# A change to a kernel

A Trainium2 kernel in raw Bass. Each change is traced through the code before it is run; then its result is given, and at the end why.

## The inputs

From the reference program:

~~~python
kernel_name = 'mk_decoder_postln_d2_seqx_r8_67c031'
~~~

The reference program's inputs, by name, type and shape:

~~~text
x: float32 [16, 128, 128]
ctx_768: float32 [16, 128, 96]
L0_attn_w_qkv: float32 [128, 384]
L0_attn_b_qkv: float32 [384]
L0_attn_w_out: float32 [128, 128]
L0_attn_b_out: float32 [128]
L0_xattn_Wv: float32 [64, 128]
L0_xattn_bv: float32 [64]
L0_xattn_Wt: float32 [64, 96]
L0_xattn_bt: float32 [64]
L0_ffn_gate_W: float32 [128, 8]
L0_ffn_gate_b: float32 [8]
L0_ffn_W1: float32 [8, 128, 256]
L0_ffn_b1: float32 [8, 256]
L0_ffn_W2: float32 [8, 256, 128]
L0_ffn_b2: float32 [8, 128]
L0_ffn_ln_gamma: float32 [128]
L0_ffn_ln_beta: float32 [128]
L1_attn_Wq: float32 [128, 128]
L1_attn_Wk: float32 [128, 128]
L1_attn_Wv: float32 [128, 128]
L1_attn_Wo: float32 [128, 128]
L1_xattn_wq: float32 [128, 128]
L1_xattn_bq: float32 [128]
L1_xattn_wk: float32 [96, 128]
L1_xattn_bk: float32 [128]
L1_xattn_wv: float32 [96, 128]
L1_xattn_bv: float32 [128]
L1_xattn_wo: float32 [128, 128]
L1_xattn_bo: float32 [128]
L1_ffn_gate: float32 [128, 16]
L1_ffn_W1: float32 [16, 128, 256]
L1_ffn_b1: float32 [16, 256]
L1_ffn_W2: float32 [16, 256, 128]
L1_ffn_b2: float32 [16, 128]
~~~

## The kernel

This version passes the check below. Parts that the changes do not touch are left out, as marked.

~~~python
import numpy as np
import concourse.bass as bass
from concourse import mybir
from contextlib import ExitStack
B, T, C, H = 16, 128, 128, 16
D = C // H
CTX = 96
XH = 64
# ... lines 9 to 14 stand in the diff
LN_EPS = 1e-5
COS_EPS = 1e-8
NORM_FLOOR = 1e-30
# ... lines 18 to 23 stand in the diff
def need(eng, sem, value):
    if isinstance(value, int) and value <= 0:
        return
# ... lines 27 to 33 stand in the diff
            return ctx.enter_context(nc.sbuf_tensor(name, shape, dt))
# ... lines 35 to 41 stand in the diff
        ident_r = sb("ident_r", [128, 128], F32R)
# ... lines 43 to 46 left out
        ones = sb("ones", [128, 128])
        sum_halves = sb("sum_halves", [128, 128])
        minus_half = sb("minus_half", [128, GB, 2])
        ln_eps = sb("ln_eps", [128, GB])
# ... lines 51 to 56 left out
        w_out0 = sb("w_out0", [128, C])
        bo0 = sb("bo0", [128, C])
# ... lines 59 to 65 stand in the diff
        btx = sb("btx", [128, 1])
# ... lines 67 to 72 left out
        bv1 = sb("bv1", [128, C])
# ... lines 74 to 88 stand in the diff
        cs = sb("cs", [128, 2, CTX])
        xT = sb("xT", [128, 2, 128])
        cT = sb("cT", [CTX, 2, 128])
        qg = sb("qg", [128, 2, UN, 128])
# ... lines 93 to 97 left out
        probs = sb("probs", [128, 4, HU, 128])
# ... lines 99 to 105 left out
        xb = sb("xb", [128, 2, C])
        y = sb("y", [128, 2, C])
        st = sb("st", [128, 2, 6])
        mv = sb("mv", [128, 2, 2])
        ve = sb("ve", [128, 2, 1])
        rs = sb("rs", [128, 2, 1])
        xgT = qg[:].rearrange("p h b c -> p h (b c)")
# ... lines 113 to 119 stand in the diff
        cosw = w1_raw[:, 5120:6144].rearrange("p (h b c) -> p h b c", h=2, b=GB)
        nrm = sb("nrm", [128, 2, GB, 2])
        rn = sb("rn", [128, 2, GB, 2])
        gst = sb("gst", [128, 2, GB, 6])
        gmv = sb("gmv", [128, 2, GB, 2])
        gve = sb("gve", [128, 2, GB])
        grs = sb("grs", [128, 2, GB])
# ... lines 127 to 131 left out
        left, hot, coef1, coef2 = (choice[:, k] for k in range(4))
        sm = sb("sm", [128, B])
        sm2 = sb("sm2", [128, B])
        g1 = sb("g1", [128, B])
# ... lines 136 to 138 left out
        cpT = w1_raw[:, 4096:4608].rearrange("p (b c) -> p b c", b=GB)
# ... lines 140 to 145 stand in the diff
        s_w1 = sem("s_w1")
# ... lines 147 to 159 stand in the diff
        FRONT = 16 * (len(front_sp) + len(front_act))
        first_sp = [(causal[:], a["causal"]), (bv0[:], rows(a["L0_attn_b_qkv"][2 * C:3 * C])),
                    (w_out0[:], a["L0_attn_w_out"])]
        first_act = [(sel[:], a["sel"]), (bq0[:], column(a["L0_attn_b_qkv"][0:C])),
                     (bk0[:], column(a["L0_attn_b_qkv"][C:2 * C])), (bo0[:], rows(a["L0_attn_b_out"]))]
# ... lines 165 to 173 stand in the diff
                   (raw[0:2 * E0, 6, :], a["L0_ffn_b1"].rearrange("e (k h) -> (e k) h", k=2)),
                   (raw[0:2 * E1, 7, :], a["L1_ffn_b1"].rearrange("e (k h) -> (e k) h", k=2)),
                   (ctx_all[:].rearrange("p (b c) -> p b c", b=B), a["ctx_768"].rearrange("b p c -> p b c")),
# ... lines 177 to 191 stand in the diff
            def __init__(self, wq, wk, wv, wo, bq, bk, bv, bo, causal, cross):
                self.wq, self.wk, self.wv, self.wo, self.bq = wq, wk, wv, wo, bq
                self.bk, self.bv, self.bo, self.causal, self.cross = bk, bv, bo, causal, cross
        class Attention:
            def __init__(self, name, layers, before):
# ... lines 197 to 250 left out
        class Round:
            def __init__(self, name, gates, first, w2, b1, b2, coef, kind):
# ... lines 253 to 265 left out
                self.boost_lo = sem(name + "_boost_lo") if kind == "boost" else None
                self.boostTs = sem(name + "_boostTs") if kind == "boost" else None
                self.tail = sem(name + "_tail") if kind != "boost" else None
                self.mv = sem(name + "_mv") if kind != "boost" else None
# ... lines 270 to 275 stand in the diff
        boosting = Round("r0", gates0, 0, w2_0, b1_0, b2_0, coef1, "boost")
        fusing = Round("r1", gates0, 0, w2_0, b1_0, b2_0, coef2, "fuse")
        later = Attention("a1", [Layer(wT[:, 2, :], wT[:, 3, :], wT[:, 4, :], wT[:, 5, :],
# ... lines 279 to 286 stand in the diff
            for l in range(len(p.layers)):
# ... lines 288 to 290 left out
                last = l + 1 == len(p.layers)
# ... lines 292 to 299 left out
        def groups(eng, step):
            step(0)
            with eng.Fori(1, NG, 1) as i:
                step(i)
# ... lines 304 to 391 left out
        TURNED = ((XH, C), (XH, CTX), (C, C), (C, C), (C, C), (C, C), (2 * E0, 128), (2 * E1, 128))
        def turned(k):
            rows, cols = TURNED[k]
            return bank[k // 4][0:cols, (k % 4) * 128:(k % 4) * 128 + rows]
        def turn_weights(pe):
            pe.wait_ge(s_late, LATE)
            pe.wait_ge(first.exp, UN * B)
            for k, (rows, cols) in enumerate(TURNED):
                last = nc.tensor.transpose(turned(k), raw[0:rows, k, 0:cols], ident[0:rows, 0:rows])
# ... lines 401 to 408 stand in the diff
        def attention_act(act, p):
            if p.before:
                act.wait_ge(*p.before)
            def step(i, par, l):
# ... lines 413 to 460 left out
        def attention_dve(dve, p, tail=None):
# ... lines 462 to 464 left out
            def step(i, par, l):
                n = 1 - par
                for g in range(UN):
# ... lines 468 to 482 left out
                    if g == 0 and real(i - 2, p.n):
# ... lines 484 to 487 left out
                        nc.vector.reduce_sum(heads, parts.rearrange("p h k d -> p h d k"), AX).then_inc(p.o_norm, 1)
                        dve.wait_ge(p.o_norm, 2 * i - 3)
                        nc.vector.tensor_tensor(heads, heads, rden[:, par, :].unsqueeze(2).broadcast_to([128, H, D]),
                                                ALU.mult).then_inc(p.o_norm, 1)
# ... lines 492 to 498 stand in the diff
                        dve.wait_ge(p.qkv, i + 2)
# ... lines 500 to 503 left out
                    if g == 2 and real(i + 1, p.n):
                        layer, _ = place(p, i + 1, l)
# ... lines 506 to 528 left out
        def attention_pool(pool, p, norms=None):
            if p.before:
                pool.wait_ge(*p.before)
            def step(i, par, l):
# ... lines 533 to 536 left out
                if real(i + 2, p.n):
                    layer, b = place(p, i + 2, l)
                    if layer is not p.layers[0]:
                        pool.wait_ge(p.x, i + 3 - B)
# ... lines 541 to 549 stand in the diff
                                            ALU.subtract).then_inc(s_split, 1)
# ... lines 551 to 557 stand in the diff
                    need(pool, p.pv, 4 * i)
                    for side in range(2):
                        ins = nc.gpsimd.tensor_tensor(padded(1 - par, side, 0), by_side(v_f32[:, 1 - par, :], side),
# ... lines 561 to 576 left out
                if norms and isinstance(i, int) and i == 3:
                    pool.wait_ge(fusing.x, NG)
            sequences(pool, p, step)
# ... lines 580 to 586 stand in the diff
                for h in range(2):
                    pe.wait_ge(x, n if i + h >= 2 else n - B + GB * (i + h + 1))
# ... lines 589 to 591 left out
                    for b in range(GB):
                        last = nc.tensor.transpose(bank[4 * h + 1][0:CTX, cols(b)],
# ... lines 594 to 663 left out
            def weights(i):
                for h in range(2):
                    act.wait_ge(p.R, i + h + 1)
                    for b in range(GB):
                        ins = nc.scalar.activation(cosw[:, h, b, :], bank[4 * h + 2][:, cols(b)], ACT.Copy,
                                                   scale=rn[:, h, b, 0:1])
                    ins.then_inc(p.weights, 1)
            def keep(i):
                for h in range(2):
                    act.wait_ge(p.T1, i + h + 1)
                    need(act, p.logits, i + h - 1)
                    need(act, p.low, i + h - 1)
                    nc.scalar.activation(x1T[:, h, :], bank[4 * h + 3][:], ACT.Copy).then_inc(p.x1T, 1)
                for h in range(2):
                    nc.scalar.activation(in_hi[:, bass.ts(i + h, GB * 128)], bank[4 * h + 3][:],
                                         ACT.Copy).then_inc(p.kept, 1)
# ... lines 680 to 827 left out
                def up(e):
                    k = i * n + e
                    need(pe, p.h, 2 * (k - 1))
                    group = bass.ts(i, GB * 128)
                    for c in range(2):
                        at = (p.first + e) * FH + c * 128
                        dst = bank[2 * (e % 2) + c][:]
                        nc.tensor.matmul(dst, w1_hi[:, at:at + 128], in_hi[:, group], start=True, stop=False)
                        nc.tensor.matmul(dst, w1_lo[:, at:at + 128], in_hi[:, group], start=False, stop=False)
                        nc.tensor.matmul(dst, w1_hi[:, at:at + 128], in_lo[:, group],
                                         start=False, stop=True).then_inc(p.up, 1)
                def down(e):
                    k = i * n + e
                    pe.wait_ge(p.h, 2 * (k + 1))
                    need(pe, p.acc, k - 1)
                    for b in range(GB):
                        for c in range(2):
                            last = nc.tensor.matmul(bank[4 + e % 2][:, cols(b)], hid[:, e % 2, c, cols(b)],
                                                    p.w2[:, e, c, :], start=(c == 0), stop=(c == 1))
                    last.then_inc(p.down, 1)
# ... lines 848 to 901 left out
        def experts_dve(dve, p):
# ... lines 903 to 913 left out
            def normalise(dst, src, m):
                dve.wait_ge(p.rstd, 2 * m)
                for b in range(GB):
                    ins = nc.vector.tensor_scalar(dst[:, b, :], src[:, b, :], gmv[:, 0, b, 0:1],
                                                  grs[:, 0, b:b + 1], ALU.subtract, ALU.mult)
                return ins
# ... lines 920 to 926 stand in the diff
                        nc.vector.scalar_tensor_tensor(
                            total[:], eo_all[:, bass.ts(i, GB * C)].rearrange("p (a b) -> p a b", a=GB), 0.5, kept,
                            ALU.mult, ALU.add).then_inc(p.boost, 1)
# ... lines 930 to 999 left out
        def experts_pool(pool, p):
# ... lines 1001 to 1018 left out
            def step(i):
                need(pool, p.cT, i)
                flat = p.coef[:].rearrange("p a b -> p (a b)")[:, bass.ts(i, GB * E1)]
                nc.gpsimd.tensor_copy(cpad[:, :, 0:n],
                                      flat.rearrange("p (a b) -> p a b", a=GB)[:, :, 0:n]).then_inc(p.padded, 1)
                if real(i - 1, NG):
                    norms(i - 1)
                    if p.kind == "boost":
                        low_boosted(i - 1)
                elif p.kind == "fuse":
                    low_boosted(NG - 1)
                else:
                    pool.wait_ge(p.gates.chain, p.gates.chained[1])
            groups(pool, step)
# ... lines 1033 to 1038 stand in the diff
            for dst, src in front_sp:
                sp.dma_start(dst, src).then_inc(s_front, 16)
            for dst, src in first_sp:
                sp.dma_start(dst, src).then_inc(s_first, 16)
            for dst, src in tokens_sp:
                sp.dma_start(dst, src).then_inc(s_tokens, 16)
# ... lines 1045 to 1055 stand in the diff
            attention_pe(pe, first)
            pe.wait_ge(s_wT, 1)
            gates_pe(pe, gates0)
# ... lines 1059 to 1066 stand in the diff
                act.dma_start(dst, src).then_inc(s_front, 16)
            for dst, src in first_act:
                act.dma_start(dst, src).then_inc(s_first, 16)
            for dst, src in w1_act:
                act.dma_start(dst, src).then_inc(s_w1, 16)
            attention_act(act, first)
            gates_act(act, gates0)
# ... lines 1074 to 1089 stand in the diff
            nc.vector.memset(cpad[:], 0.0)
# ... lines 1091 to 1104 left out
            nc.vector.memset(sm2[:], 0.0).then_inc(s_const, 1)
            attention_dve(dve, first)
            dve.wait_ge(s_late, LATE)
# ... lines 1108 to 1115 stand in the diff
            attention_pool(pool, first)
            pool.wait_ge(s_late, LATE)
# ... lines 1118 to 1130 stand in the diff
    h = p // D
# ... lines 1132 to 1134 left out
    return {
        "ident": np.eye(128, dtype=np.float32),
        "causal": np.where(p[:, None] >= p[None, :], 0.0, -BIG).astype(np.float32),
# ... lines 1138 to 1143 stand in the diff
    from concourse.bass_utils import run_bass_kernel_spmd as _run
    nc = _bacc.Bacc("TRN2", target_bir_lowering=False, num_devices=1)
    arrays, aps = {}, {}
    given = {name: np.ascontiguousarray(inputs[name]) for name in _INS}
    for name, v in {**given, **constants()}.items():
# ... lines 1149 to 1154 stand in the diff
~~~

## The check

Each version is built for the chip and then run in the instruction-level simulator with its race detector on. The run must end, and the outputs must be finite and agree with the reference within bounds. A version can fail by a data race, a semaphore race, a deadlock, NaN or inf, wrong values, a read of memory that it has not written, or a refusal by the build. The simulator fills memory that was never written with NaN and refuses most reads of bytes that still belong to an earlier tile.

## Change 1, to the kernel above

~~~diff
--- before.py
+++ after.py
@@ -9,6 +9,13 @@
 FH = 256
 E0, E1 = 8, 16
 GB = 4
+XS = 132
+TOP = 3
+SLOT = 128
+NT = B * TOP + E1 - 1
+QUADS = (NT + 3) // 4
+PACK = 2 * FH + 2 + C
+ROUND = 8388608.0
 NG = B // GB
 HU = 4
 UN = H // HU
@@ -18,6 +25,8 @@
 BIG = 1e30
 F32 = mybir.dt.float32
 F32R = mybir.dt.float32r
+BF16 = mybir.dt.bfloat16
+I32 = mybir.dt.int32
 ALU = mybir.AluOpType
 ACT = mybir.ActivationFunctionType
 AX = mybir.AxisListType.X
@@ -27,7 +36,7 @@
     eng.wait_ge(sem, value)
 def real(b, n):
     return not isinstance(b, int) or 0 <= b < n
-def decoder(nc, a, out):
+def decoder(nc, a, out, slot_x, slot_y):
     ctx = ExitStack()
     with ctx:
         def sb(name, shape, dt=F32):
@@ -35,7 +44,7 @@
         def sem(name):
             return ctx.enter_context(nc.semaphore(name))
         bank = [ctx.enter_context(nc.psum_tensor(f"bank{n}", [128, 512], F32)) for n in range(8)]
-        x_all = sb("x_all", [128, B * C])
+        x_all = sb("x_all", [128, B * XS])
         ctx_all = sb("ctx_all", [128, B * CTX])
         ident = sb("ident", [128, 128])
         causal = sb("causal", [128, 128])
@@ -59,7 +68,6 @@
         raw = sb("raw", [128, 8, 128])
         wT = sb("wT", [128, 8, 128])
         b1_0 = wT[:, 6, 0:2 * E0]
-        b1_1 = wT[:, 7, 0:2 * E1]
         wv_cos = sb("wv_cos", [128, 128])
         wt_cos = sb("wt_cos", [CTX, 128])
         bvx = sb("bvx", [128, 1])
@@ -74,15 +82,14 @@
         bo1 = sb("bo1", [128, C])
         gate_w0 = sb("gate_w0", [128, 128])
         gate_b0 = sb("gate_b0", [128, E0])
-        gate_w1 = sb("gate_w1", [128, 128])
+        gate_w1 = sb("gate_w1", [128, E1])
         gamma = sb("gamma", [128, C])
         beta = sb("beta", [128, C])
-        w1_hi = sb("w1_hi", [128, (E0 + E1) * FH], F32R)
-        w1_lo = sb("w1_lo", [128, (E0 + E1) * FH], F32R)
+        w1_parts = sb("w1_parts", [128, 2 * E0 * FH], F32R)
+        w1_hi, w1_lo = (w1_parts[:, k * E0 * FH:(k + 1) * E0 * FH] for k in range(2))
         w2_0 = sb("w2_0", [128, E0, 2, C])
-        w2_1 = sb("w2_1", [128, E1, 2, C])
+        pack = sb("pack", [128, E1, PACK])
         b2_0 = sb("b2_0", [128, C])
-        b2_1 = sb("b2_1", [128, C])
         rank0 = sb("rank0", [128, E0])
         rank1 = sb("rank1", [128, E1])
         xs = sb("xs", [128, 2, C])
@@ -113,7 +120,7 @@
         x1T = sb("x1T", [128, 2, GB * 128])
         cgT = kj[0:CTX].rearrange("p h b c -> p h (b c)")
         yg = sb("yg", [128, 2, GB, C])
-        w1_raw = sb("w1_raw", [128, (E0 + E1) * FH])
+        w1_raw = sb("w1_raw", [128, 6144])
         cosine_T = w1_raw[:, 0:4096].rearrange("p (k h c) -> p k h c", k=4, h=2)
         vT, tT, sq = (cosine_T[:, k] for k in range(3))
         diag = w1_raw[:, 4096:5120].rearrange("p (h b c) -> p h b c", h=2, b=GB)
@@ -140,6 +147,53 @@
         total = w1_raw[:, 2560:3072].rearrange("p (b c) -> p b c", b=GB)
         norm1 = raw[:, 0:4, :]
         xo = raw[:, 4:8, :]
+        x_pay = x_all[:].rearrange("p (b c) -> p b c", b=B)[:, :, C:XS]
+        tokens3 = sb("tokens3", [128, B])
+        earlier = sb("earlier", [128, 128], BF16)
+        ones_bf = sb("ones_bf", [128, 128], BF16)
+        earlier_f = sb("earlier_f", [128, 128])
+        tri_e = sb("tri_e", [128, E1 * E1])
+        slot_id = sb("slot_id", [128, 4 * QUADS])
+        tile_at = sb("tile_at", [128, 4 * QUADS])
+        picked = sb("picked", [128, TOP, (B + 1) * E1], BF16)
+        at_most = sb("at_most", [128, TOP, B])
+        left_a = w1_raw[:, 0:256].rearrange("p (b e) -> p b e", e=E1)
+        left_b = w1_raw[:, 256:512].rearrange("p (b e) -> p b e", e=E1)
+        keyed = w1_raw[:, 512:768].rearrange("p (b e) -> p b e", e=E1)
+        soft = w1_raw[:, 768:1024].rearrange("p (b e) -> p b e", e=E1)
+        placed_at = w1_raw[:, 1024:1280].rearrange("p (b e) -> p b e", e=E1)
+        placed_by = w1_raw[:, 1280:2048].rearrange("p (k b e) -> p k b e", k=TOP, e=E1)
+        reach = w1_raw[:, 2048:3072].rearrange("p (t e) -> p t e", e=E1)
+        tri_by = w1_raw[:, 3072:3328].rearrange("p (o e) -> p o e", e=E1)
+        best_rank = sb("best_rank", [128, B])
+        tiles_of = sb("tiles_of", [128, E1])
+        starts = sb("starts", [128, E1])
+        ends = sb("ends", [128, E1])
+        slot_f = sb("slot_f", [128, TOP, B])
+        slot_i = sb("slot_i", [128, TOP, B], I32)
+        owner_f = sb("owner_f", [128, 4 * QUADS])
+        owner_i = sb("owner_i", [128, 4 * QUADS], I32)
+        peak = sb("peak", [128, TOP, B])
+        gate = sb("gate", [128, TOP, B])
+        soft_sum = sb("soft_sum", [128, B])
+        soft_rec = sb("soft_rec", [128, B])
+        keptT = w1_raw[:, 3328:5376]
+        xq = w2_0[:].rearrange("p e k c -> p (e k c)")[:, 0:12 * XS].rearrange("p (n j c) -> p n j c", n=3, j=4)
+        xqT = x1T[:].rearrange("p h (b c) -> p h b c", b=4)
+        flat = probs[:].rearrange("p a b c -> p (a b c)")
+        wq_buf = flat[:, 0:4 * (FH + 2)].rearrange("p (n c) -> p n c", n=4)
+        hidT = flat[:, 4 * (FH + 2):4 * (FH + 2) + 4 * SLOT].rearrange("p (n c s) -> p n c s", n=2, c=2)
+        eo = qg[:, 0]
+        eq_a = sb("eq_a", [128, 4])
+        eq_b = sb("eq_b", [128, 4])
+        row_i = sb("row_i", [128, 2, 4], I32)
+        yt = w1_raw[:, 0:2 * GB * TOP * C].rearrange("p (n b k c) -> p n b k c", n=2, b=GB, k=TOP)
+        zt = w1_raw[:, 3328:3328 + 2 * GB * C].rearrange("p (n b c) -> p n b c", n=2, b=GB)
+        tt = w1_raw[:, 4352:4352 + 2 * GB * C].rearrange("p (n b c) -> p n b c", n=2, b=GB)
+        shift = sb("shift", [128, 2, GB])
+        minus_mu = sb("minus_mu", [128, 2, GB])
+        minus_one = sb("minus_one", [128, GB])
+        zo = raw[:].rearrange("p (h b) c -> p h b c", h=2)
         s_front = sem("s_front")
         s_first = sem("s_first")
         s_tokens = sem("s_tokens")
@@ -147,13 +201,15 @@
         s_split = sem("s_split")
         s_late = sem("s_late")
         s_const = sem("s_const")
+        s_pack = sem("s_pack")
+        s_fill = sem("s_fill")
         s_rawT = sem("s_rawT")
         s_wT = sem("s_wT")
         def column(v):
             return v.rearrange("(c o) -> c o", o=1)
         def rows(v):
             return v.partition_broadcast(128)
-        x_view = x_all[:].rearrange("p (b c) -> p b c", b=B)
+        x_view = x_all[:].rearrange("p (b c) -> p b c", b=B)[:, :, 0:C]
         x_rows = a["x"].rearrange("b p c -> p b c")
         front_sp = [(x_view[:, 0:GB], x_rows[:, 0:GB]), (ident[:], a["ident"])]
         front_act = [(w_qkv[:], a["L0_attn_w_qkv"])]
@@ -165,9 +221,8 @@
         FIRST = 16 * (len(first_sp) + len(first_act))
         tokens_sp = [(x_view[:, g:g + GB], x_rows[:, g:g + GB]) for g in range(GB, B, GB)]
         TOKENS = 16 * len(tokens_sp)
-        w1_view = w1_raw[:].rearrange("p (e h) -> p e h", e=E0 + E1)
-        w1_act = [(w1_view[:, 0:E0], a["L0_ffn_W1"].rearrange("e c h -> c e h")),
-                  (w1_view[:, E0:E0 + E1], a["L1_ffn_W1"].rearrange("e c h -> c e h"))]
+        w1_view = w1_raw[:, 0:E0 * FH].rearrange("p (e h) -> p e h", e=E0)
+        w1_act = [(w1_view, a["L0_ffn_W1"].rearrange("e c h -> c e h"))]
         late_sp = [(raw[0:XH, 0, :], a["L0_xattn_Wv"]), (raw[0:XH, 1, 0:CTX], a["L0_xattn_Wt"]),
                    (raw[:, 2, :], a["L1_attn_Wq"]), (raw[:, 3, :], a["L1_attn_Wk"]),
                    (raw[:, 4, :], a["L1_attn_Wv"]), (raw[:, 5, :], a["L1_attn_Wo"]),
@@ -177,15 +232,25 @@
                    (bvx[0:XH], column(a["L0_xattn_bv"])),
                    (btx[0:XH], column(a["L0_xattn_bt"])), (btx[XH:128], column(a["L0_xattn_bt"])),
                    (gate_w0[:, 0:E0], a["L0_ffn_gate_W"]), (gate_b0[:], rows(a["L0_ffn_gate_b"])),
-                   (rank0[:], rows(a["rank0"])), (gate_w1[:, 0:E1], a["L1_ffn_gate"]), (rank1[:], rows(a["rank1"])),
-                   (b2_0[0:E0, :], a["L0_ffn_b2"]), (b2_1[0:E1, :], a["L1_ffn_b2"]),
+                   (rank0[:], rows(a["rank0"])), (gate_w1[:], a["L1_ffn_gate"]), (rank1[:], rows(a["rank1"])),
+                   (b2_0[0:E0, :], a["L0_ffn_b2"]),
                    (gamma[:], rows(a["L0_ffn_ln_gamma"])), (beta[:], rows(a["L0_ffn_ln_beta"])),
                    (wqx[:], a["L1_xattn_wq"]), (wkx[:], a["L1_xattn_wk"]),
                    (wvx[:], a["L1_xattn_wv"]), (wox[:], a["L1_xattn_wo"]),
                    (bq1[:], column(a["L1_xattn_bq"])), (bk1[:], column(a["L1_xattn_bk"])),
                    (bv1[:], rows(a["L1_xattn_bv"])), (bo1[:], rows(a["L1_xattn_bo"])),
                    (w2_0[:], a["L0_ffn_W2"].rearrange("e (k h) c -> h e k c", k=2)),
-                   (w2_1[:], a["L1_ffn_W2"].rearrange("e (k h) c -> h e k c", k=2))]
+                   (earlier_f[:], a["before"]), (tri_e[:], rows(a["tri_e"])),
+                   (slot_id[:], a["slot_id"]), (tile_at[:], rows(a["tile_at"])),
+                   (tokens3[:], a["tokens3"])]
+        pack_sp = [(pack[:, :, 0:FH], a["L1_ffn_W1"].rearrange("e c h -> c e h")),
+                   (pack[:, :, FH:FH + C], a["L1_ffn_W2"][:, 0:128].rearrange("e h c -> h e c")),
+                   (pack[:, :, FH + C:2 * FH], a["L1_ffn_W2"][:, 128:256].rearrange("e h c -> h e c")),
+                   (pack[:, :, 2 * FH + 2:PACK], rows(a["L1_ffn_b2"]))]
+        PACKED = 16 * len(pack_sp)
+        fills_sp = [(slot_x.rearrange("(t p) c -> t p c", p=SLOT),
+                     a["empty"].rearrange("(o p) c -> o p c", o=1).broadcast_to([4 * QUADS, SLOT, XS]))]
+        FILLED = 16 * len(fills_sp)
         LATE = 16 * len(late_sp)
         CONSTS = 14
         class Layer:
@@ -270,6 +335,41 @@
                 self.rstd = sem(name + "_rstd") if kind != "boost" else None
                 self.x = sem(name + "_x") if kind != "boost" else None
                 self.out = sem(name + "_out") if kind == "mix" else None
+        class Sparse:
+            def __init__(self, name, before):
+                self.x, self.n, self.y = before.x, before.n, before.y
+                for_ = name + "_"
+                self.turned = sem(for_ + "turned")
+                self.kept = sem(for_ + "kept")
+                self.logits = sem(for_ + "logits")
+                self.chain = sem(for_ + "chain")
+                self.left = sem(for_ + "left")
+                self.picked = sem(for_ + "picked")
+                self.soft = sem(for_ + "soft")
+                self.prefix = sem(for_ + "prefix")
+                self.placed = sem(for_ + "placed")
+                self.owners = sem(for_ + "owners")
+                self.gated = sem(for_ + "gated")
+                self.sent = sem(for_ + "sent")
+                self.quad = [sem(for_ + f"quad{k}") for k in range(3)]
+                self.quadT = sem(for_ + "quadT")
+                self.quadTs = sem(for_ + "quadTs")
+                self.row = sem(for_ + "row")
+                self.w = sem(for_ + "w")
+                self.up = sem(for_ + "up")
+                self.h = sem(for_ + "h")
+                self.down = sem(for_ + "down")
+                self.eo = sem(for_ + "eo")
+                self.back = [sem(for_ + f"back{k}") for k in range(4)]
+                self.rows = [sem(for_ + f"rows{k}") for k in range(2)]
+                self.z = sem(for_ + "z")
+                self.zx = sem(for_ + "zx")
+                self.sum = sem(for_ + "sum")
+                self.mv = sem(for_ + "mv")
+                self.rstd = sem(for_ + "rstd")
+                self.done = sem(for_ + "done")
+                self.out = [sem(for_ + f"out{k}") for k in range(2)]
+                self.links = 0
         first = Attention("a0", [Layer(w_qkv[:, 0:C], w_qkv[:, C:2 * C], w_qkv[:, 2 * C:3 * C], w_out0[:],
                                        bq0, bk0, bv0, bo0, True, False)], None)
         gates0 = Gates("g0", E0, gate_w0, gate_b0, rank0, True, first)
@@ -279,8 +379,7 @@
                                        zero_col, zero_col, zero_row, zero_row, True, False),
                                  Layer(wqx[:], wkx[:], wvx[:], wox[:], bq1, bk1, bv1, bo1, False, True)],
                           (fusing.total, NG))
-        gates1 = Gates("g1", E1, gate_w1, None, rank1, False, later)
-        mixing = Round("r2", gates1, E0, w2_1, b1_1, b2_1, coef1, "mix")
+        routed = Sparse("s1", later)
         def sequences(eng, p, step):
             for i in range(-2, 4):
                 step(i, i % 2, 0)
@@ -401,8 +500,12 @@
             last.then_inc(s_rawT, 1)
         def keep_weights(act):
             act.wait_ge(s_rawT, 1)
-            for k, (rows, cols) in enumerate(TURNED):
+            for k, (rows, cols) in reversed(list(enumerate(TURNED))):
                 places = {0: [wv_cos[:, 0:XH]], 1: [wt_cos[:, 0:XH], wt_cos[:, XH:128]]}
+                if k == 7:
+                    nc.scalar.activation(pack[:, :, 2 * FH:2 * FH + 2],
+                                         turned(k).rearrange("p (e c) -> p e c", c=2), ACT.Copy)
+                    continue
                 for dst in places.get(k, [wT[0:cols, k, 0:rows]]):
                     last = nc.scalar.activation(dst, turned(k), ACT.Copy)
             last.then_inc(s_wT, 1)
@@ -492,7 +595,7 @@
                     if g == 1 and real(i - 3, p.n):
                         dve.wait_ge(p.rstd, 2 * i - 4)
                         _, b = place(p, i - 3, l)
-                        nc.vector.tensor_scalar(x_all[:, bass.ts(b, C)], y[:, n, :], mv[:, n, 0:1],
+                        nc.vector.tensor_scalar(x_all[:, bass.ds(b * XS, C)], y[:, n, :], mv[:, n, 0:1],
                                                 rs[:, n, :], ALU.subtract, ALU.mult).then_inc(p.x, 1)
                     if g == 1 and real(i + 1, p.n):
                         layer, _ = place(p, i + 1, l)
@@ -541,9 +644,9 @@
                     need(pool, p.turned, i + 1)
                     if layer.cross:
                         nc.gpsimd.tensor_copy(cs[:, par, :], ctx_all[:, bass.ts(b, CTX)])
-                    nc.gpsimd.tensor_copy(xs[:, par, :], x_all[:, bass.ts(b, C)]).then_inc(p.copied, 1)
+                    nc.gpsimd.tensor_copy(xs[:, par, :], x_all[:, bass.ds(b * XS, C)]).then_inc(p.copied, 1)
                 if p is first and real(i, p.n):
-                    part = bass.ts(i, (E0 + E1) * FH // B)
+                    part = bass.ts(i, E0 * FH // B)
                     nc.gpsimd.tensor_copy(w1_hi[:, part], w1_raw[:, part]).then_inc(s_split, 1)
                     pool.wait_ge(s_split, 2 * i + 1)
                     nc.gpsimd.tensor_tensor(w1_lo[:, part], w1_raw[:, part], w1_hi[:, part],
@@ -551,7 +654,7 @@
                 if real(i - 2, p.n):
                     need(pool, p.y, i - 3)
                     layer, b = place(p, i - 2, l)
-                    nc.gpsimd.tensor_tensor(xb[:, par, :], x_all[:, bass.ts(b, C)], layer.bo[:],
+                    nc.gpsimd.tensor_tensor(xb[:, par, :], x_all[:, bass.ds(b * XS, C)], layer.bo[:],
                                             ALU.add).then_inc(p.res, 1)
                 if real(i + 1, p.n):
                     pool.wait_ge(p.v, i + 2)
@@ -580,7 +683,7 @@
         def cols(b):
             return slice(b * 128, (b + 1) * 128)
         def tokens(i):
-            return x_all[:, bass.ts(i, GB * C)].rearrange("p (a b) -> p a b", a=GB)
+            return x_all[:, bass.ds(i * (GB * XS), GB * XS)].rearrange("p (a b) -> p a b", a=GB)[:, :, 0:C]
         def gates_pe(pe, p):
             x, n = p.before
             def front(i):
@@ -920,7 +1023,7 @@
             def every(t):
                 return t[:].unsqueeze(1).broadcast_to([128, GB, C])
             def tail(i, part):
-                kept = x_all[:, bass.ts(i, GB * C)].rearrange("p (a b) -> p a b", a=GB)
+                kept = x_all[:, bass.ds(i * (GB * XS), GB * XS)].rearrange("p (a b) -> p a b", a=GB)[:, :, 0:C]
                 if p.kind == "boost":
                     if part == 0:
                         need(dve, p.boostT, i)
@@ -1033,6 +1136,295 @@
             if p.kind == "fuse":
                 return norms
             norms(NG - 1)
+        def quad_tiles(q):
+            return range(4 * q, min(4 * q + 4, NT))
+        def route_pe(pe, p):
+            for i in range(NG):
+                pe.wait_ge(p.x, p.n - B + GB * (i + 1))
+                for b in range(GB):
+                    last = nc.tensor.transpose(bank[i][:, cols(b)], tokens(i)[:, b, :], ident[:])
+                last.then_inc(p.turned, 1)
+            for i in range(NG):
+                pe.wait_ge(p.kept, i + 1)
+                for b in range(GB):
+                    at = (GB * i + b) * E1
+                    last = nc.tensor.matmul(bank[4][:, at:at + E1], keptT[:, bass.ts(GB * i + b, 128)], gate_w1[:],
+                                            start=True, stop=True)
+                last.then_inc(p.logits, 1)
+            for k in range(TOP):
+                pe.wait_ge(p.picked, k + 1)
+                nc.tensor.matmul(bank[5][:, 0:(B + 1) * E1], earlier[:], picked[:, k, :], start=(k == 0), stop=False)
+                for d in range(1, B + 1):
+                    last = nc.tensor.matmul(bank[5][:, d * E1:(B + 1) * E1], ones_bf[:],
+                                            picked[:, k, 0:(B + 1 - d) * E1], start=False,
+                                            stop=(k == TOP - 1 and d == B))
+                last.then_inc(p.prefix, 1)
+        def route_act(act, p):
+            for i in range(NG):
+                act.wait_ge(p.turned, i + 1)
+                nc.scalar.activation(keptT[:, bass.ts(i, GB * 128)], bank[i][:], ACT.Copy).then_inc(p.kept, 1)
+            act.wait_ge(p.left, 2)
+            nc.scalar.activation(soft[:], left_a[:], ACT.Exp).then_inc(p.soft, 1)
+            act.wait_ge(p.picked, TOP)
+            nc.scalar.activation(gate[:], peak[:], ACT.Exp).then_inc(p.soft, 1)
+        def route_dve(dve, p):
+            def chained(ins):
+                p.links += 1
+                ins.then_inc(p.chain, 1)
+                dve.wait_ge(p.chain, p.links)
+            def each(t):
+                return t.unsqueeze(2).broadcast_to([128, B, E1])
+            nc.vector.tensor_copy(x_pay[:, :, 0], tokens3[:])
+            nc.vector.memset(x_pay[:, :, 3], 0.0)
+            nc.vector.tensor_copy(earlier[:], earlier_f[:]).then_inc(p.left, 1)
+            dve.wait_ge(p.logits, NG)
+            ranks = rank1[:].unsqueeze(1).broadcast_to([128, B, E1])
+            logits = bank[4][:, 0:B * E1].rearrange("p (b e) -> p b e", e=E1)
+            chained(nc.vector.reduce_max(best_rank[:], logits, AX))
+            nc.vector.tensor_tensor(left_a, logits, each(best_rank[:]), ALU.subtract).then_inc(p.left, 1)
+            dve.wait_ge(p.left, 2)
+            left = left_a
+            for k in range(TOP):
+                hot = picked[:, k, 0:B * E1].rearrange("p (b e) -> p b e", e=E1)
+                if k == 0:
+                    chained(nc.vector.scalar_tensor_tensor(keyed, left, 0.0, ranks, ALU.is_equal, ALU.mult))
+                else:
+                    chained(nc.vector.reduce_max(peak[:, k, :], left, AX))
+                    chained(nc.vector.tensor_tensor(keyed, left, each(peak[:, k, :]), ALU.is_equal))
+                    chained(nc.vector.tensor_tensor(keyed, keyed, ranks, ALU.mult))
+                chained(nc.vector.reduce_max(best_rank[:], keyed, AX))
+                nc.vector.tensor_tensor(hot, keyed, each(best_rank[:]), ALU.is_equal).then_inc(p.picked, 1)
+                dve.wait_ge(p.picked, k + 1)
+                if k + 1 < TOP:
+                    chained(nc.vector.scalar_tensor_tensor(left_b, hot, -BIG, left, ALU.mult, ALU.add))
+                    left = left_b
+            dve.wait_ge(p.prefix, TOP)
+            ahead = bank[5][:, 0:B * E1].rearrange("p (b e) -> p b e", e=E1)
+            chained(nc.vector.tensor_scalar(tiles_of[:], bank[5][:, B * E1:(B + 1) * E1], SLOT / 2 - 0.5, 1.0 / SLOT,
+                                            ALU.add, ALU.mult))
+            chained(nc.vector.tensor_scalar(tiles_of[:], tiles_of[:], ROUND, ROUND, ALU.add, ALU.subtract))
+            chained(nc.vector.tensor_tensor(tri_by, tri_e[:].rearrange("p (o e) -> p o e", e=E1),
+                                            tiles_of[:].unsqueeze(1).broadcast_to([128, E1, E1]), ALU.mult))
+            chained(nc.vector.reduce_sum(starts[:], tri_by, AX))
+            chained(nc.vector.tensor_tensor(placed_at, ahead, starts[:].unsqueeze(1).broadcast_to([128, B, E1]),
+                                            ALU.add))
+            every = picked[:, :, 0:B * E1].rearrange("p k (b e) -> p k b e", e=E1)
+            for k in range(TOP):
+                chained(nc.vector.tensor_tensor(placed_by[:, k], every[:, k], placed_at, ALU.mult))
+            chained(nc.vector.reduce_sum(slot_f[:].rearrange("p k b -> p (k b)"),
+                                         placed_by.rearrange("p k b e -> p (k b) e"), AX))
+            nc.vector.tensor_copy(x_pay[:, :, 1], slot_f[:, 0, :]).then_inc(p.placed, 1)
+            nc.vector.tensor_copy(x_pay[:, :, 2], slot_f[:, 2, :]).then_inc(p.placed, 1)
+            nc.vector.tensor_copy(slot_i[:], slot_f[:]).then_inc(p.placed, 1)
+            chained(nc.vector.scalar_tensor_tensor(ends[:], tiles_of[:], float(SLOT), starts[:], ALU.mult, ALU.add))
+            chained(nc.vector.tensor_tensor(reach[0:1], tile_at[0:1, :].unsqueeze(2).broadcast_to([1, 4 * QUADS, E1]),
+                                            ends[0:1, :].unsqueeze(1).broadcast_to([1, 4 * QUADS, E1]), ALU.is_ge))
+            chained(nc.vector.reduce_sum(owner_f[0:1, :], reach[0:1], AX))
+            nc.vector.tensor_scalar(owner_i[0:1, :], owner_f[0:1, :], float(E1 - 1), float(PACK),
+                                    ALU.min, ALU.mult).then_inc(p.owners, 1)
+            dve.wait_ge(p.soft, 2)
+            chained(nc.vector.reduce_sum(soft_sum[:], soft, AX))
+            chained(nc.vector.reciprocal(soft_rec[:], soft_sum[:]))
+            chained(nc.vector.tensor_tensor(gate[:], gate[:], soft_rec[:].unsqueeze(1).broadcast_to([128, TOP, B]),
+                                            ALU.mult))
+            chained(nc.vector.reduce_sum(soft_sum[:], gate[:].rearrange("p k b -> p b k"), AX))
+            chained(nc.vector.tensor_scalar(soft_sum[:], soft_sum[:], 1e-12, None, ALU.max))
+            chained(nc.vector.reciprocal(soft_rec[:], soft_sum[:]))
+            nc.vector.tensor_tensor(gate[:], gate[:], soft_rec[:].unsqueeze(1).broadcast_to([128, TOP, B]),
+                                    ALU.mult).then_inc(p.gated, 1)
+        def owners(kind, q):
+            _, at = nc.values_load_multi_w_load_instructions(owner_i[0:1, 4 * q:4 * q + 4], engines=[kind],
+                                                             min_val=0, max_val=(E1 - 1) * PACK)
+            return at
+        packed = pack[:].rearrange("p e c -> p (e c)")
+        def tiles_pe(pe, p):
+            pe.wait_ge(s_pack, PACKED)
+            pe.wait_ge(p.owners, 1)
+            def turn_quad(q):
+                pe.wait_ge(p.quad[q % 3], 16 * (q // 3 + 1))
+                need(pe, p.quadTs, q - 1)
+                for j in range(4):
+                    last = nc.tensor.transpose(bank[q % 2][:, cols(j)], xq[:, q % 3, j, 0:C], ident[:])
+                last.then_inc(p.quadT, 1)
+            def up(t):
+                pe.wait_ge(p.w, t + 1)
+                need(pe, p.h, t - 1)
+                for c in range(2):
+                    last = nc.tensor.matmul(bank[2 + t % 2][:, cols(c)], wq_buf[:, t % 4, cols(c)],
+                                            xqT[:, t // 4 % 2, t % 4, :], start=True, stop=True)
+                last.then_inc(p.up, 1)
+            def down(t, at):
+                pe.wait_ge(p.h, t + 1)
+                need(pe, p.eo, t - 1)
+                for c in range(2):
+                    last = nc.tensor.matmul(bank[4 + t % 2][:, 0:C], hidT[:, t % 2, c, :],
+                                            packed[:, bass.ds(at + (FH + c * C), C)], start=(c == 0), stop=(c == 1))
+                last.then_inc(p.down, 1)
+            turn_quad(0)
+            last = None
+            for q in range(QUADS):
+                at = owners(mybir.EngineType.PE, q)
+                for t in quad_tiles(q):
+                    if t % 4 == 0:
+                        pe.wait_ge(p.quadTs, q + 1)
+                    up(t)
+                    if t % 4 == 1 and q + 1 < QUADS:
+                        turn_quad(q + 1)
+                    if t > 0:
+                        down(t - 1, last)
+                    last = at[t % 4]
+            down(NT - 1, last)
+        def tiles_act(act, p):
+            def keep_quad(q):
+                act.wait_ge(p.quadT, q + 1)
+                need(act, p.up, 4 * (q - 1))
+                nc.scalar.activation(xqT[:, q % 2].rearrange("p a b -> p (a b)"), bank[q % 2][:],
+                                     ACT.Copy).then_inc(p.quadTs, 1)
+            keep_quad(0)
+            for q in range(QUADS):
+                for t in quad_tiles(q):
+                    act.wait_ge(p.up, t + 1)
+                    need(act, p.down, t - 1)
+                    for c in range(2):
+                        ins = nc.scalar.activation(hidT[:, t % 2, c, :], bank[2 + t % 2][:, cols(c)], ACT.Relu,
+                                                   bias=wq_buf[:, t % 4, FH + c:FH + c + 1])
+                    ins.then_inc(p.h, 1)
+                    if t % 4 == 2 and q + 1 < QUADS:
+                        keep_quad(q + 1)
+        def tiles_dve(dve, p):
+            dve.wait_ge(p.owners, 1)
+            dve.wait_ge(s_pack, PACKED)
+            place = {}
+            def weights(t):
+                if t % 4 == 0:
+                    for j, at in enumerate(owners(mybir.EngineType.DVE, t // 4)):
+                        place[t + j] = at
+                need(dve, p.h, t - 3)
+                nc.vector.tensor_copy(wq_buf[:, t % 4, 0:FH], packed[:, bass.ds(place[t], FH)])
+                nc.vector.tensor_copy(wq_buf[:, t % 4, FH:FH + 2],
+                                      packed[:, bass.ds(place[t] + 2 * FH, 2)]).then_inc(p.w, 1)
+            def rows_of(q):
+                dve.wait_ge(p.quad[q % 3], 16 * (q // 3 + 1))
+                need(dve, p.back[3], 16 * (q - 1))
+                here = slot_id[:, 4 * q:4 * q + 4]
+                nc.vector.tensor_tensor(eq_a[:], xq[:, q % 3, :, C + 1], here, ALU.is_equal).then_inc(p.row, 1)
+                nc.vector.tensor_tensor(eq_b[:], xq[:, q % 3, :, C + 2], here, ALU.is_equal).then_inc(p.row, 1)
+                dve.wait_ge(p.row, 4 * q + 2)
+                nc.vector.tensor_tensor(eq_b[:], eq_b[:], eq_a[:], ALU.subtract).then_inc(p.row, 1)
+                dve.wait_ge(p.row, 4 * q + 3)
+                nc.vector.tensor_tensor(row_i[:, q % 2, :], xq[:, q % 3, :, C], eq_b[:], ALU.add).then_inc(p.row, 1)
+            def keep(t):
+                dve.wait_ge(p.down, t + 1)
+                need(dve, p.back[t % 4], 16 * (t // 4))
+                nc.vector.tensor_tensor(eo[:, t % 4, :], bank[4 + t % 2][:, 0:C],
+                                        packed[:, bass.ds(place[t] + (2 * FH + 2), C)], ALU.add).then_inc(p.eo, 1)
+            weights(0)
+            weights(1)
+            rows_of(0)
+            for t in range(NT):
+                if t + 2 < NT:
+                    weights(t + 2)
+                keep(t)
+                if t % 4 == 2 and t // 4 + 1 < QUADS:
+                    rows_of(t // 4 + 1)
+        def sparse_pool(pool, p):
+            pool.wait_ge(s_fill, FILLED)
+            pool.wait_ge(p.placed, TOP)
+            for k in range(TOP):
+                for b in range(B):
+                    nc.gpsimd.indirect_dma_start(slot_x, bass.IndirectOffsetOnAxis(ap=slot_i[:, k, b:b + 1], axis=0),
+                                                 x_all[:, bass.ts(b, XS)], None).then_inc(p.sent, 16)
+            for t in range(NT):
+                if t % 4 == 0:
+                    pool.wait_ge(p.row, 4 * (t // 4 + 1))
+                pool.wait_ge(p.eo, t + 1)
+                nc.gpsimd.indirect_dma_start(slot_y,
+                                             bass.IndirectOffsetOnAxis(ap=row_i[:, t // 4 % 2, t % 4:t % 4 + 1], axis=0),
+                                             eo[:, t % 4, :], None).then_inc(p.back[t % 4], 16)
+            for i in range(NG):
+                pool.wait_ge(p.z, i + 1)
+                nc.gpsimd.tensor_tensor(zt[:, i % 2], zt[:, i % 2], tokens(i), ALU.add).then_inc(p.zx, 1)
+                if i > 0:
+                    deviations(pool, p, i - 1)
+            deviations(pool, p, NG - 1)
+        def deviations(pool, p, i):
+            pool.wait_ge(p.mv, i + 1)
+            nc.gpsimd.tensor_tensor(gve[:, i % 2, :], gmv[:, i % 2, :, 1], ln_eps[:], ALU.add)
+            nc.gpsimd.tensor_tensor(minus_mu[:, i % 2, :], gmv[:, i % 2, :, 0], minus_one[:], ALU.mult).then_inc(p.rstd, 1)
+            pool.wait_ge(p.rstd, 3 * i + 1)
+            nc.gpsimd.tensor_tensor(grs[:, i % 2, :], gve[:, i % 2, :], minus_half[:, :, 0], ALU.pow).then_inc(p.rstd, 1)
+            pool.wait_ge(p.rstd, 3 * i + 2)
+            nc.gpsimd.tensor_tensor(shift[:, i % 2, :], minus_mu[:, i % 2, :], grs[:, i % 2, :],
+                                    ALU.mult).then_inc(p.rstd, 1)
+        def combine_act(act, p):
+            act.wait_ge(p.gated, 1)
+            def scale(i):
+                act.wait_ge(p.rows[i % 2], 16 * (i // 2 + 1))
+                need(act, p.sum, 2 * (i - 1))
+                for b in range(GB):
+                    ins = nc.scalar.activation(zt[:, i % 2, b, :], yt[:, i % 2, b, 1, :], ACT.Copy,
+                                               scale=gate[:, 1, GB * i + b:GB * i + b + 1])
+                ins.then_inc(p.z, 1)
+            def normal(i):
+                act.wait_ge(p.rstd, 3 * (i + 1))
+                need(act, p.out[i % 2], 16 * (i // 2))
+                for b in range(GB):
+                    ins = nc.scalar.activation(zo[:, i % 2, b, :], tt[:, i % 2, b, :], ACT.Identity,
+                                               bias=shift[:, i % 2, b:b + 1], scale=grs[:, i % 2, b:b + 1])
+                ins.then_inc(p.done, 1)
+            for i in range(NG):
+                scale(i)
+                if i > 0:
+                    normal(i - 1)
+            normal(NG - 1)
+        def combine_dve(dve, p):
+            def sums(i):
+                dve.wait_ge(p.rows[i % 2], 16 * (i // 2 + 1))
+                dve.wait_ge(p.zx, i + 1)
+                need(dve, p.done, i - 1)
+                for b in range(GB):
+                    ins = nc.vector.scalar_tensor_tensor(tt[:, i % 2, b, :], yt[:, i % 2, b, 0, :],
+                                                         gate[:, 0, GB * i + b:GB * i + b + 1], zt[:, i % 2, b, :],
+                                                         ALU.mult, ALU.add)
+                ins.then_inc(p.sum, 1)
+                dve.wait_ge(p.sum, 2 * i + 1)
+                for b in range(GB):
+                    ins = nc.vector.scalar_tensor_tensor(tt[:, i % 2, b, :], yt[:, i % 2, b, 2, :],
+                                                         gate[:, 2, GB * i + b:GB * i + b + 1], tt[:, i % 2, b, :],
+                                                         ALU.mult, ALU.add)
+                ins.then_inc(p.sum, 1)
+                dve.wait_ge(p.sum, 2 * i + 2)
+                for b in range(GB):
+                    nc.vector.bn_stats(gst[:, i % 2, b, :], tt[:, i % 2, b, :])
+                dve.drain()
+                for b in range(GB):
+                    ins = nc.vector.bn_aggr(gmv[:, i % 2, b, :], gst[:, i % 2, b, :])
+                ins.then_inc(p.mv, 1)
+            for i in range(NG):
+                sums(i)
+        def sparse_sp(sp, p):
+            sp.wait_ge(p.sent, 16 * TOP * B)
+            rows_x = slot_x.rearrange("(q j s) c -> q s j c", j=4, s=SLOT)
+            for q in range(QUADS):
+                need(sp, p.quadT, q - 2)
+                need(sp, p.row, 4 * (q - 2))
+                sp.dma_start(xq[:, q % 3], rows_x[q]).then_inc(p.quad[q % 3], 16)
+            for k in range(4):
+                sp.wait_ge(p.back[k], 16 * ((NT - k + 3) // 4))
+            rows_y = slot_y[0:TOP * B * T, :].rearrange("(b t k) c -> t b (k c)", b=B, k=TOP)
+            for i in range(NG):
+                need(sp, p.sum, 2 * (i - 1))
+                need(sp, p.z, i - 1)
+                sp.dma_start(yt[:, i % 2].rearrange("p b k c -> p b (k c)"), rows_y[:, GB * i:GB * (i + 1), :]
+                             ).then_inc(p.rows[i % 2], 16)
+                if i > 0:
+                    stored(sp, p, i - 1)
+            stored(sp, p, NG - 1)
+            for k in range(2):
+                sp.wait_ge(p.out[k], 16 * NG // 2)
+        def stored(sp, p, i):
+            sp.wait_ge(p.done, i + 1)
+            sp.dma_start(out[bass.ts(i, GB), :, :].rearrange("b p c -> p b c"), zo[:, i % 2]).then_inc(p.out[i % 2], 16)
         block = ctx.enter_context(nc.Block())
         @block.sync
         def _(sp):
@@ -1045,11 +1437,11 @@
             sp.wait_ge(s_const, 4)
             for dst, src in late_sp:
                 sp.dma_start(dst, src).then_inc(s_late, 16)
-            def step(i):
-                sp.wait_ge(mixing.x, i + 1)
-                sp.dma_start(out[bass.ts(i, GB), :, :].rearrange("b p c -> p b c"), xo[:]).then_inc(mixing.out, 16)
-            groups(sp, step)
-            sp.wait_ge(mixing.out, 16 * NG)
+            for dst, src in pack_sp:
+                sp.dma_start(dst, src).then_inc(s_pack, 16)
+            for dst, src in fills_sp:
+                sp.dma_start(dst, src).then_inc(s_fill, 16)
+            sparse_sp(sp, routed)
         @block.tensor
         def _(pe):
             pe.wait_ge(s_front, FRONT)
@@ -1059,8 +1451,8 @@
             experts_pe(pe, boosting)
             experts_pe(pe, fusing)
             attention_pe(pe, later)
-            gates_pe(pe, gates1)
-            experts_pe(pe, mixing)
+            route_pe(pe, routed)
+            tiles_pe(pe, routed)
         @block.scalar
         def _(act):
             for dst, src in front_act:
@@ -1074,16 +1466,19 @@
             experts_act(act, boosting)
             experts_act(act, fusing)
             attention_act(act, later)
-            gates_act(act, gates1)
-            experts_act(act, mixing)
+            route_act(act, routed)
+            tiles_act(act, routed)
+            combine_act(act, routed)
         @block.vector
         def _(dve):
             nc.vector.memset(b2_0[:], 0.0).then_inc(s_const, 1)
-            nc.vector.memset(b2_1[:], 0.0).then_inc(s_const, 1)
+            nc.vector.memset(picked[:], 0.0).then_inc(s_const, 1)
             nc.vector.memset(gate_w0[:], 0.0).then_inc(s_const, 1)
-            nc.vector.memset(gate_w1[:], 0.0).then_inc(s_const, 1)
+            nc.vector.memset(peak[:], 0.0).then_inc(s_const, 1)
             nc.vector.memset(v_pad[:].rearrange("p a b c -> p (a b c)").bitcast(F32), 0.0).then_inc(s_const, 1)
             nc.vector.memset(ones[:], 1.0)
+            nc.vector.memset(ones_bf[:], 1.0)
+            nc.vector.memset(minus_one[:], -1.0)
             nc.vector.memset(minus_half[:], -0.5)
             nc.vector.memset(zero_col[:], 0.0)
             nc.vector.memset(zero_row[:], 0.0)
@@ -1108,8 +1503,9 @@
             gates_dve(dve, gates0)
             experts_dve(dve, boosting)
             attention_dve(dve, later, experts_dve(dve, fusing))
-            gates_dve(dve, gates1)
-            experts_dve(dve, mixing)
+            route_dve(dve, routed)
+            tiles_dve(dve, routed)
+            combine_dve(dve, routed)
         @block.gpsimd
         def _(pool):
             pool.wait_ge(s_front, FRONT)
@@ -1118,13 +1514,17 @@
             gates_pool(pool, gates0)
             experts_pool(pool, boosting)
             attention_pool(pool, later, experts_pool(pool, fusing))
-            gates_pool(pool, gates1)
-            experts_pool(pool, mixing)
+            sparse_pool(pool, routed)
 _INS = ['x', 'ctx_768', 'L0_attn_w_qkv', 'L0_attn_b_qkv', 'L0_attn_w_out', 'L0_attn_b_out', 'L0_xattn_Wv',
         'L0_xattn_bv', 'L0_xattn_Wt', 'L0_xattn_bt', 'L0_ffn_gate_W', 'L0_ffn_gate_b', 'L0_ffn_W1', 'L0_ffn_b1',
         'L0_ffn_W2', 'L0_ffn_b2', 'L0_ffn_ln_gamma', 'L0_ffn_ln_beta', 'L1_attn_Wq', 'L1_attn_Wk', 'L1_attn_Wv',
         'L1_attn_Wo', 'L1_xattn_wq', 'L1_xattn_bq', 'L1_xattn_wk', 'L1_xattn_bk', 'L1_xattn_wv', 'L1_xattn_bv',
         'L1_xattn_wo', 'L1_xattn_bo', 'L1_ffn_gate', 'L1_ffn_W1', 'L1_ffn_b1', 'L1_ffn_W2', 'L1_ffn_b2']
+def empty_rows():
+    row = np.zeros((SLOT, XS), np.float32)
+    row[:, C] = TOP * B * T + np.arange(SLOT)
+    row[:, C + 1:C + 3] = -1.0
+    return row
 def constants():
     p = np.arange(128)
     sel = np.zeros((128, 2, UN), np.float32)
@@ -1138,6 +1538,12 @@
         "sel": sel,
         "rank0": np.arange(E0, 0, -1).astype(np.float32),
         "rank1": np.arange(E1, 0, -1).astype(np.float32),
+        "before": (p[:, None] < p[None, :]).astype(np.float32),
+        "tri_e": (SLOT * np.tril(np.ones((E1, E1)), -1)).astype(np.float32).reshape(-1),
+        "slot_id": (p[:, None] + SLOT * np.arange(4 * QUADS)[None, :]).astype(np.float32),
+        "tile_at": (SLOT * np.arange(4 * QUADS)).astype(np.float32),
+        "tokens3": (TOP * (p[:, None] + T * np.arange(B)[None, :]) + 1).astype(np.float32),
+        "empty": empty_rows(),
     }
 def kernel(**inputs):
     import concourse.bacc as _bacc
@@ -1149,6 +1555,8 @@
         arrays[f"in_{name}"] = v
         aps[name] = nc.dram_tensor(f"in_{name}", v.shape, mybir.dt.from_np(v.dtype), kind="ExternalInput").ap()
     out = nc.dram_tensor("out_0", (B, T, C), F32, kind="ExternalOutput").ap()
-    decoder(nc, aps, out)
+    slot_x = nc.dram_tensor("slot_x", (4 * QUADS * SLOT, XS), F32, kind="Internal").ap()
+    slot_y = nc.dram_tensor("slot_y", (TOP * B * T + SLOT, C), F32, kind="Internal").ap()
+    decoder(nc, aps, out, slot_x, slot_y)
     r = _run(nc, [arrays], core_ids=[0])
     return r.results[0]["out_0"]
~~~

### Trace

1. Hunks in order.
- Constants: XS=132, TOP=3, SLOT=128, NT=48+15=63, QUADS=16, PACK=642; dtypes BF16 and I32.
- `x_all` gets a row pitch of 132; `b1_1`, `b2_1`, `w2_1` go; `w1_parts` and `pack` come; `gate_w1` becomes [128,16].
- Routing buffers and aliases over `w1_raw`, `w2_0`, `x1T`, `probs`, `qg`, `raw`.
- Loads: one W1 DMA, new late constants, `s_pack` (4 DMAs), `s_fill` (1 DMA).
- The `Sparse` semaphores replace `gates1` and `mixing`.
- `keep_weights` is reversed; x offsets become `bass.ds`.
- New route, tiles, combine, Pool and SP code.
- The memsets change; DRAM `slot_x` [8192,132] and `slot_y` [6272,128] are added.

2. Space per partition. `w1_hi`/`w1_lo` fall from 49152 B to 16384 B (-32768). `w2_1` 16384 B becomes `pack` 41088 B (+24704). `b2_1` and `gate_w1` give back 960 B, and `x_all` adds 256 B. Net so far is -8768. The small buffers (`picked` 1632, `tri_e` 1024, `earlier_f` 512 and the rest) add about 6 KB. The total does not grow.

3. Aliases. `xq` needs 1584 of 2048 floats; `wq_buf` plus `hidT` need 1032+512=1544 of 2048. `yt` covers `w1_raw` 0:3072, `zt` 3328:4352, `tt` 4352:5376. `keptT` shares the last two, but its PE readers finish before `p.logits` reaches 4, which DVE awaits. `yt` is loaded only after every `back` wait, and those follow the DVE routing reads. No live overlap.

4. Start-up counts. SP waits `s_const` 4; the first four DVE memsets still increment once each, and `b2_0` and `gate_w0` are among them. W1 is now 2048 columns and Pool's part is 2048/16=128. The wait on `s_w1` is in lines left out, so its constant cannot be examined.

5. `keep_weights` reversed: k=7 writes `pack[:, :, 512:514]` from 32 columns and continues; the last iteration is k=0, so `last` exists and `s_wT` follows everything on ACT. The pack DMAs write 0:256, 256:384, 384:512 and 514:642. With columns 512:514 every byte has one writer.

6. `route_pe` banks: transposes go to banks 0 to 3 after `p.x` reaches 20, 24, 28, 32. Could bank 2 still be read by the attention's tail? The attention's bank uses are left out; the matter stays open. Banks 4 and 5 are touched after the wait for 32, so those are settled.

7. Prefix in bank 5: the first matmul starts over columns 0:272, and all later ones have `start=False` inside that range. The Trainium skill's PSUM page says such a matmul adds where the bit is set, which it is. Block 16 of `picked` is zero from the memset, and the d=16 matmul leaves block 0's total, so columns 256:272 collect all counts. DVE waits `p.prefix` 3.

8. Arithmetic. Tiles: count 0 gives 0.496→0, 1 gives 0.504→1, 128 gives 1.496→1, 129 gives 1.504→2; adding 2^23 rounds to an integer. The tile sum is at most 63. Keys are ranks 16..1, so zeros never equal `best_rank`. `slot_f` is a sum with one nonzero term. `x_pay` 1 and 2 hold the slots of k=0 and k=2; row = 3t+1+eq(k2)-eq(k0), so k=0,1,2 give 3t, 3t+1, 3t+2.

9. Scatter into `slot_x`: Pool waits `s_fill` 16 and `p.placed` 3. `x_pay` columns 0 and 3 were written earlier on DVE, ahead of those increments. 48 DMAs share `p.sent`, but SP waits only for the full 768. Slots are unique, so the indices within and between these DMAs are distinct.

10. Quad pipeline. SP for q=3 needs `quadT` 1 and `row` 4, so quad 0 is released. PE `turn_quad(q)` needs `quadTs` q-1, so bank q%2 is free. ACT `keep_quad(q)` needs `up` 4(q-1), so `xqT` half q%2 is free. SP's middle trip q=8 needs `quadT` 6, `row` 24; the last, q=15, needs 13 and 52. Each is reachable before its consumer.

11. Tile pipeline. t=0: weights 0 and 1, rows_of(0), weights 2, keep(0). PE: up(0), up(1), turn_quad(1), down(0), so keep(0) is met. Weights(30) waits `h` 27, releasing tile 26's slot for PE and the ACT bias. `hidT` waits `down` t-1; bank 4+t%2 waits `eo` t-1. Last: down(62) follows `h` 63. No cycle appears.

12. `row_i`: rows_of(q) waits `back[3]` 16(q-1). Are `back[0..2]` covered? keep of tiles 4(q-1)+0,1,2 comes first and waits 16(q-1) on each. Closed.

13. Dynamic weights: `owner_i` is at most 15*642=9630; the largest end is 9630+642=10272, the size of `pack`. PE and DVE wait `p.owners` before loading registers. Tile 63 is clipped by `ALU.min`. `last` from the previous quad outlives the next load; Bacc allocates registers.

14. Scatter into `slot_y`: empty slots go to rows 6144+s. Tiles t and t+1 may both carry empty slot s, and only t and t+4 are ordered by `back`. Two writes of one dump row are therefore unordered in DRAM. Within one DMA the rows are unique. `rows_y` ends at 6144, so no value depends on them. Whether the detector resolves indirect destinations to rows cannot be read from the code; this is a real exposure to B.

15. Final waits: `back[0]` 16*(66//4)=256 for 16 tiles, `back[3]` 16*15=240 for tiles 3..59. All 6144 real rows are written before `yt` loads.

16. Combine: scale(i) waits `sum` 2(i-1), freeing `zt`; sums(i) waits `done` i-1, freeing `tt`, `gmv` and `shift`. SP issues rows(1), stored(0), rows(2); stored(0) needs normal(0), which follows scale(1), whose rows are already requested. i=3: scale(3) needs `sum` 4, normal(3) needs `rstd` 12, met by deviations(3). `out` ends at 32 on each semaphore. No hang.

17. Operand legality: Pool reads only SBUF; each DVE op has at most one PSUM input (`logits`, bank 5, bank 4+t%2); bf16 outputs go to SBUF and matmul output is fp32. `deviations` reads `gve`, written by the Pool instruction before the one waited on. The wait is for the later Pool instruction's increment, which covers the `gve` write issued before it, and here each core reads its own partitions.

18. Weighing. No certain fault was found. The riskiest access is the unordered dump-row write of step 14; `rows_y = slot_y[0:TOP * B * T, :]` keeps it out of every result, though a row-exact detector could object. Unseen are the `s_w1` wait and the attention's banks. The forecast is that the version passes.

Verdict before the run: it passes the check (chance of passing: 66 in 100).

### Result

The version failed with a data race.

~~~text
RaceCondition: Single-core race (core 0)
WRITE(slot_y) without proper synchronization with prior op WRITE(slot_y) that updates s1_back3 to 16, but this WRITE only waited on s1_back3 >= 0. Both are SDMA packets (numbered per (queue, engine) ring, over the whole run, in the order their producers registered them): prior is packet #51 on SWDGE queue 0 (qPoolDynamic) engine 8; current is packet #54 on SWDGE queue 0 (qPoolDynamic) engine 8: same ring (engine 8), but no packet from #51 up to (not including) #54 carries DMB or WB, and a bit on the later packet itself orders nothing before it. Remedy: DMB or WB on the earlier packet (or one b [cut]
Prior Instruction I-12731 :  PL DMACopy out=[dt.float32@slot_y_set:[[128, 6272], [1, 128]]] in=[dt.float32@qg_set+384:[[1024, 128], [1, 128]], dt.int32@row_i_set+3:[[8, 128], [1, 1]], R[Pool_last_index_12729]] queue=qPoolDynamic mode=Copy oob_is_err=True cce_op=AluOpType.bypass single_packet=False ant_dge_precooked=False  update:S[s1_back3]+=16
Current Instruction I-12744 :  PL DMACopy out=[dt.float32@slot_y_set:[[128, 6272], [1, 128]]] in=[dt.float32@qg_set+256:[[1024, 128], [1, 128]], dt.int32@row_i_set+6:[[8, 128], [1, 1]], R[Pool_last_index_12742]] queue=qPoolDynamic mode=Copy oob_is_err=True cce_op=AluOpType.bypass single_packet=False ant_dge_precooked=False  update:S[s1_back2]+=16
~~~

## Trying a fix

Step 14: `qg_set+384` with `s1_back3` to 16 is tile 3; `qg_set+256` with `row_i_set+6` is tile 6. Their empty slots share dump rows, and only tiles four apart are ordered. Each `t % 4` needs its own 128 dump rows. The message is cut at its remedy.

~~~diff
--- before.py
+++ after.py
@@ -249,6 +249,6 @@
                    (pack[:, :, 2 * FH + 2:PACK], rows(a["L1_ffn_b2"]))]
         PACKED = 16 * len(pack_sp)
-        fills_sp = [(slot_x.rearrange("(t p) c -> t p c", p=SLOT),
-                     a["empty"].rearrange("(o p) c -> o p c", o=1).broadcast_to([4 * QUADS, SLOT, XS]))]
+        fills_sp = [(slot_x.rearrange("(t p) c -> t p c", p=4 * SLOT),
+                     a["empty"].rearrange("(o p) c -> o p c", o=1).broadcast_to([QUADS, 4 * SLOT, XS]))]
         FILLED = 16 * len(fills_sp)
         LATE = 16 * len(late_sp)
@@ -1522,6 +1522,6 @@
         'L1_xattn_wo', 'L1_xattn_bo', 'L1_ffn_gate', 'L1_ffn_W1', 'L1_ffn_b1', 'L1_ffn_W2', 'L1_ffn_b2']
 def empty_rows():
-    row = np.zeros((SLOT, XS), np.float32)
-    row[:, C] = TOP * B * T + np.arange(SLOT)
+    row = np.zeros((4 * SLOT, XS), np.float32)
+    row[:, C] = TOP * B * T + np.arange(4 * SLOT)
     row[:, C + 1:C + 3] = -1.0
     return row
@@ -1557,5 +1557,5 @@
     out = nc.dram_tensor("out_0", (B, T, C), F32, kind="ExternalOutput").ap()
     slot_x = nc.dram_tensor("slot_x", (4 * QUADS * SLOT, XS), F32, kind="Internal").ap()
-    slot_y = nc.dram_tensor("slot_y", (TOP * B * T + SLOT, C), F32, kind="Internal").ap()
+    slot_y = nc.dram_tensor("slot_y", (TOP * B * T + 4 * SLOT, C), F32, kind="Internal").ap()
     decoder(nc, aps, out, slot_x, slot_y)
     r = _run(nc, [arrays], core_ids=[0])
~~~

Tile t now dumps into rows 6144 + 128 * (t % 4) + s. Only tiles a multiple of four apart share a row, and `keep` waits for `back[t % 4]` before `p.eo` releases the later scatter. The fill still covers 16 * 512 = 8192 rows with one DMA, so `FILLED` stays 16; `slot_y` grows to 6656 rows. The combine phase may not have run yet, so a later fault could still show. Chance of passing: 82 in 100.

The patched version passed the check.

The pass confirms that separate dump rows per `t % 4` cure the race and add no wait; it was not run on a chip. It costs 384 more rows in `slot_y` and a 512-row `empty`. The cause's "only tiles four apart are ordered" is too narrow: DVE issues `keep` in order, so tiles four or more apart are. No second place shows: the `slot_x` scatters use unique slots.

## Why change 1 failed

Two DMAs that write the same bytes need a completion wait between them or separate rows. By the Trainium skill's DMA page, sharing an engine or queue does not order their writes. Before the change there was no `slot_y`, so no scatter could meet another there.

Checker only: `rows_y` stops at row 6144, so no result reads a dump row whichever write lands.

The trace in hindsight. Step 14 found the collision, but step 18 dismissed it because `rows_y = slot_y[0:TOP * B * T, :]` keeps dump rows out of every result. That answers wrong values. The stated check fails any data race, read or not, so it closed the wrong question. Leaving the detector's resolution open did not help: a row-exact detector sees the shared row and a tensor-wide one sees more.

The trace also never asked whether collisions occur. Of 63*128=8064 slots, 6144 are used, leaving 1920 empty, and every tile with any empty slot has slot 127 empty. With 384 choices per expert on average, about three tiles, tiles with empty slots within distance three were to be expected.

Step 14's "only t and t+4 are ordered by `back`" is too narrow too. As step 12 uses it, `keep` waits for the scatter four tiles back, and the order of `keep` on DVE carries that to every greater distance. That distance is why four sets of dump rows are enough in the patched version.

To carry over. When padding rows of several indirect scatters in flight go to a shared dump area, compute the row for each tile and the distance the completion waits cover. That nobody reads the rows clears the values, not this race check.
